# A change to a kernel

A Trainium2 kernel in raw Bass. Each change is traced through the code before it is run; then its result is given, and at the end why.

## The inputs

The reference program's inputs, by name, type and shape:

~~~text
x: float32 [64, 64, 1024]
itok_B_0_15: int32 [64]
itok_B_1_14: int32 [64]
L0_cond_weights: float32 [16, 64, 64]
L0_ffn_router_w: float32 [8, 1024]
L0_ffn_router_b: float32 [8]
L0_ffn_A: float32 [8, 16, 1024]
L0_ffn_Bm: float32 [8, 1024, 16]
L1_cond_weight: float32 [16, 1024, 1024]
L1_ffn_base_w: float32 [1024, 1024]
L1_ffn_base_b: float32 [1024]
L1_ffn_A: float32 [64, 1024]
L1_ffn_B: float32 [16, 1024, 64]
L1_ffn_router_w: float32 [16, 1024]
~~~

## The kernel

This version passes the check below. Parts that the changes do not touch are left out, as marked.

~~~python
from contextlib import ExitStack
import concourse.bass as bass
from concourse import mybir
F32 = mybir.dt.float32
F32R = mybir.dt.float32r
I32 = mybir.dt.int32
ALU = mybir.AluOpType
ACT = mybir.ActivationFunctionType
AX = mybir.AxisListType
P = 128
NB, C, D = 64, 64, 1024
KC = D // P
NW = 16
E0, R0 = 8, 16
E1, R1 = 16, 64
Z0 = E0 + E0 * R0
Z1 = R1 + E1
Z2 = 2 * R1 + E1
GB = 4
GR = GB * C
# ... lines 21 to 24 left out
SLOTS = 2 * PAIRS_MAX + 16
LATE = 6
DUMMY = NB
BIG = 3.0e38
NT = NB // 2
TOK = NB * C
NX = 2 * TOK // P + E1
# ... lines 32 to 37 stand in the diff
HRING = 8
T_LOAD, T_STORE, T_ADAPTER = 0, SLOTS, 2 * SLOTS
T_START = T_ADAPTER + NW + 1
T_ODD = T_START + NW + 2
T_USED = T_ODD + NW + 1
T_PLAN = T_USED + 1
T_ALONE = T_PLAN + NW + 1
T_BATCH = T_ALONE + SLOTS // 2
T_END = T_BATCH + NB
def finishes(i):
    direct = [KEPT + i - 1] if i else []
    away = [] if i == LAST else list(range(i * KEPT // LAST, (i + 1) * KEPT // LAST))
    return direct + away
ORDER = [t for i in range(LAST + 1) for t in finishes(i)]
def mixed(s):
    return [(FIRST + n // 16, n % 16) for n in range(s * MIXED * 16 // NX, (s + 1) * MIXED * 16 // NX)]
# ... lines 54 to 59 left out
        self.engine.wait_ge(self.sem, self.value)
def bcast(ap, axis, n):
    shape = list(ap.shape)
    shape.insert(axis, n)
    return ap.unsqueeze(axis).broadcast_to(shape)
def build(nc, xT, id0, id1, w0, p0T, rb0, b0T, w1T, baseT, q1T, bias1, out):
    acts = nc.dram_tensor("act_scratch", (2 * NB + SLOTS, P, KC * C), F32, kind="Internal").ap()
# ... lines 67 to 73 stand in the diff
            return ctx.enter_context(nc.semaphore(name))
        def sb(stack, name, shape, dt=F32):
            return stack.enter_context(nc.sbuf_tensor(name, shape, dt))
        with ExitStack() as s:
# ... lines 78 to 83 stand in the diff
        ident = sb(ctx, "ident", [P, P])
        before = sb(ctx, "before", [P, P], F32R)
        ones = sb(ctx, "ones", [P, P], F32R)
        iota = sb(ctx, "iota", [P, P])
        table = sb(ctx, "table", [1, T_END], I32)
        ids0 = sb(ctx, "ids0", [1, NB], I32)
        bias = sb(ctx, "bias", [P, KC])
        desc0 = sb(ctx, "desc0", [P, GT, E0])
        desc1 = sb(ctx, "desc1", [P, E1])
# ... lines 93 to 95 left out
        tok = sb(ctx, "tok", [P, NT])
        gate = sb(ctx, "gate", [P, 2, NT])
        slots = sb(ctx, "slots", [P, 2 * NT], I32)
        rows = sb(ctx, "rows", [P, NX], I32)
        etab = sb(ctx, "etab", [1, NX], I32)
        with ExitStack() as s:
            xg = [sb(s, f"xg{i}", [P, KC, GR]) for i in range(RING)]
            x1g = [sb(s, "x1g0", [P, GB, KC, C])]
            p0 = sb(s, "p0", [P, KC, Z0])
            w0tab = sb(s, "w0tab", [P, NW * C])
# ... lines 106 to 108 left out
            b0raw = sb(s, "b0raw", [P, D])
            q1raw = sb(s, "q1raw", [P, KC, Z1])
            idx = sb(s, "idx", [P, 1280])
        base_hi = sb(ctx, "base_hi", [P, KC, D], F32R)
        base_lo = sb(ctx, "base_lo", [P, KC, D], F32R)
        with ExitStack() as s:
            hot_a = sb(s, "hot_a", [P, 2 * NT, NX], F32R)
            hot_b = [sb(s, f"hot_b{i}", [P, 8, P], F32R) for i in range(2)]
# ... lines 117 to 123 stand in the diff
        xp_lo = sb(ctx, "xp_lo", [P, KC, P], F32R)
        xp = sb(ctx, "xp", [P, 2, 2, KC, C])
        with ExitStack() as s:
            x1g.append(sb(s, "x1g1", [P, GB, KC, C]))
        with ExitStack() as s:
            yp = sb(s, "yp", [P, D])
            yT = sb(s, "yT", [P, 2, KC, C])
        nat = [sb(ctx, f"nat{i}", [P, D]) for i in range(2)]
        with ExitStack() as s:
            b0_hi = sb(s, "b0_hi", [P, D], F32R)
            b0_lo = sb(s, "b0_lo", [P, D], F32R)
            h0_hi = sb(s, "h0_hi", [P, GR], F32R)
            h0_lo = sb(s, "h0_lo", [P, GR], F32R)
        with ExitStack() as s:
            yq_hi = sb(s, "yq_hi", [P, KC, P], F32R)
            yq_lo = sb(s, "yq_lo", [P, KC, P], F32R)
            rawb = sb(s, "rawb", [P, D])
# ... lines 141 to 143 left out
        with ExitStack() as s:
            lg = sb(s, "lg", [P, NT, E1])
            rt = sb(s, "rt", [P, 6, NT, E1])
            hot = sb(s, "hot", [P, NT, E1], F32R)
            hot_sum = sb(s, "hot_sum", [P, E1], F32R)
            etab_f = sb(s, "etab_f", [1, NX])
            rv = sb(s, "rv", [P, 9, NT])
            ev = sb(s, "ev", [P, 5, E1])
        with ExitStack() as s:
# ... lines 153 to 158 stand in the diff
        z_ps = bank(0)[:, 0:GT * Z0].rearrange("p (m z) -> p m z", m=GT)
        yz_ps = bank(1)[:, 0:GT * Z0].rearrange("p (m z) -> p m z", m=GT)
        h0T_ps = bank(2)[:, 0:GR]
        rh_ps = bank(2)[:, 0:2 * Z1]
        def hwT_ps(m):
            return bank(2 + m % 2 * 5)[:, 0:2 * P].rearrange("p (a r) -> p a r", a=2)
        def turned(f, h):
            return bank((0, 1, 2, 7)[f % 2 * 2 + h])
# ... lines 167 to 224 left out
        route_chain = sem("route_chain")
# ... lines 226 to 230 left out
        exp_lo_done = sem("exp_lo_done")
        yr_in = [sem(f"yr_in{i}") for i in range(2)]
        yh_done = sem("yh_done")
        yl_done = sem("yl_done")
        y_used = sem("y_used")
        kept_done = sem("kept_done")
        kept_out = [sem(f"kept_out{i}") for i in range(2)]
# ... lines 238 to 245 left out
        g_in = [sem(f"g_in{i}") for i in range(FRING)]
        x1t_in = [sem(f"x1t_in{i}") for i in range(FRING)]
        fin_in = [sem(f"fin_in{i}") for i in range(FRING)]
        x1b_done = sem("x1b_done")
        base_taken = sem("base_taken")
        n1_done = sem("n1_done")
        n2_done = sem("n2_done")
        ft_done = sem("ft_done")
        out_ready = sem("out_ready")
        out_stored = [sem(f"out_stored{i}") for i in range(FRING)]
# ... lines 256 to 297 left out
        nseq_ps = bank(7)[0:NW, 33:34]
        pos_ps = bank(7)[0:NB, 34:35]
        start_ps = bank(7)[0:NB, 35:35 + NW + 2]
        rows_ps = bank(7)[0:1, 64:64 + T_PLAN]
        assert 64 + T_PLAN <= 320 and 512 + T_END <= 956
        fill_ps = bank(7)[0:1, 320:320 + SLOTS]
        home_ps = bank(7)[0:NB, 416:416 + NW + 2]
        batch_ps = bank(7)[0:1, 440:440 + NB]
        block = ctx.enter_context(nc.Block())
        def w_used(e):
            return e.value_load(table[0:1, T_USED:T_USED + 1], min_val=1, max_val=NW)
        def start_of(e, u):
            return e.value_load(table[0:1, bass.ds(T_START + u, 1)], min_val=0, max_val=PAIRS_MAX)
        def xp_of(j, total, ks, b=slice(0, 2)):
            return xp[:, bass.ds(slot_of(j, total), 1), b, ks, :].rearrange("p a b i c -> p (a b) i c")
        def alone(e, j):
            return e.value_load(table[0:1, bass.ds(T_ALONE + j, 1)], min_val=0, max_val=1)
        def slot_of(j, total):
            return (j + total) % 2
        def yps_of(j, total, h):
            return psum[:, bass.ds((slot_of(j, total) * 2 + 3 + h) * 512, 512)]
        def plan_of(e, u):
            w = e.value_load(table[0:1, bass.ds(T_PLAN + u, 1)], min_val=0, max_val=(1 << 14) - 1)
# ... lines 321 to 324 left out
        def _(sp):
            def load_x(g, slot):
                sp.dma_start(xg[slot][:, :, :], xT[bass.ds(g, 1), :, :, :].rearrange("g p i r -> p (g i) r")
# ... lines 328 to 334 left out
            def store_x(g, slot):
                sp.wait_ge(x1_added, 4 * g + 4)
                sp.dma_start(x1s[bass.ds(g * GB, GB), :, :].rearrange("b p (i c) -> p b i c", c=C),
# ... lines 338 to 350 left out
            def load_pair(j):
                for h in range(2):
                    b = sp.value_load(table[0:1, bass.ds(T_LOAD + 2 * j + h, 1)], min_val=0, max_val=2 * NB + SLOTS - 1)
                    sp.dma_start(xp[:, bass.ds(slot_of(j, total), 1), h, :, :].rearrange("p a i c -> p (a i) c"),
                                 acts[bass.ds(b, 1), :, :].rearrange("b p (i c) -> p (b i) c", c=C)
                                 ).then_inc(xp_in, 16)
            def store_pair(j):
                home = [sp.value_load(table[0:1, bass.ds(T_STORE + 2 * j + h, 1)], min_val=0, max_val=NB + SLOTS - 1)
                        for h in range(2)]
                sp.wait_ge(yT_ready, 2 * j + 5)
                for h in range(2):
                    sp.dma_start(yTs[bass.ds(home[h], 1), :, :].rearrange("b p (i c) -> p (b i) c", c=C),
                                 yT[:, h, :, :]).then_inc(yT_out, 16)
                sp.wait_ge(rhl_ready, 2 * j + 5)
                for h in range(2):
                    sp.dma_start(rhs[bass.ds(home[h], 1), :, :].rearrange("b c z -> (b c) z"),
                                 rhl[h * C:(h + 1) * C, :]).then_inc(rh_out, 16)
            load_pair(1)
            sp.dma_start(rawb[:, :], baseT[0, :, :]).then_inc(rawb_in, 16)
            with sp.Fori(0, total) as j:
# ... lines 371 to 374 left out
                with sp.If(j < KC - 1):
                    chunk = baseT[bass.ds(nc.s_assert_within(j + 1, 1, KC - 1), 1), :, :].rearrange("a p d -> p (a d)")
# ... lines 377 to 379 left out
            def load_y(t):
                sp.dma_start(xp[:, t % 2, :, :, :],
                             yTs[2 * t:2 * t + 2, :, :].rearrange("b p (i c) -> p b i c", c=C)
                             ).then_inc(yr_in[t % 2], 16)
            def keep(t):
                sp.wait_ge(kept_done, 2 * t + 2)
                sp.dma_start(bas[t, :, :], nat[t % 2][:, :]).then_inc(kept_out[t % 2], 16)
            sp.wait_ge(rh_out, total * 32 + 64)
            sp.dma_start(lg[:, :, :], rhs[0:NB, :, 2 * R1:Z2].rearrange("(t h) c z -> (h c) t z", h=2)
                         ).then_inc(lg_in, 16)
            sp.wait_ge(yT_out, total * 32 + 64)
            sp.wait_ge(xp_lo_done, total * 2 + 2)
            load_y(2)
            for t in range(FIRST):
# ... lines 394 to 400 stand in the diff
                t = ORDER[f]
                if f >= FRING:
                    sp.wait_ge(out_stored[f % FRING], 32 * (f // FRING))
                for h in range(2):
                    sp.dma_start(x1t[f % FRING][:, h, :, :],
                                 x1s[bass.ds(batch_of(t, h), 1), :, :].rearrange("b p (i c) -> p (b i) c", c=C)
                                 ).then_inc(x1t_in[f % FRING], 16)
            for s in range(NX):
                sp.wait_ge(dl_dve, s + 1)
                sp.wait_ge(dl_act, s + 1)
                sp.dma_start(dls[s * P:(s + 1) * P, :], dl[s % DRING][:, :]).then_inc(dl_out[s % DRING], 16)
                for t, n in mixed(s):
# ... lines 413 to 440 stand in the diff
                if t + 2 < NT:
                    sp.wait_ge(yl_done, 4 * t)
                    load_y(t + 2)
                for _t in finishes(i):
                    store_out(f)
                    if f >= 1 and f - 1 + FRING < NT:
                        load_kept(f - 1 + FRING)
# ... lines 448 to 454 stand in the diff
            pool.iota(part_i, pattern=[[0, 1]], base=0, channel_multiplier=1).then_inc(iota_done, 1)
            pool.memset(x1g[0][0:1, 0, 0, 1:2], 0.0).then_inc(yT_out, 64)
            pool.memset(x1g[0][0:1, 0, 0, 2:3], 0.0).then_inc(rh_out, 64)
            pool.memset(x1g[0][0:1, 0, 0, 3:4], 0.0).then_inc(yp_act, 1)
            pool.memset(x1g[0][0:1, 0, 0, 4:5], 0.0).then_inc(yp_dve, 1)
            pool.memset(x1g[0][0:1, 0, 0, 5:6], 0.0).then_inc(yq_lo_done, 1)
# ... lines 461 to 469 left out
            pool.affine_select(out=ident[:, :], in_=ident[:, :], compare_op=ALU.not_equal, fill=1.0,
                               base=0, pattern=[[-1, P]], channel_multiplier=1).then_inc(ident_done, 1)
            pool.affine_select(out=xp[:, 0, 1, 0:2, :].rearrange("p i c -> p (i c)"),
                               in_=xp[:, 0, 0, 0:2, :].rearrange("p i c -> p (i c)"), compare_op=ALU.is_gt, fill=0.0,
                               base=0, pattern=[[1, P]], channel_multiplier=-1).then_inc(ident_done, 1)
# ... lines 475 to 478 left out
            def w0_block(g, slot):
                for m in range(GT):
                    for h in range(2):
                        a = pool.value_load(ids0[0:1, bass.ds(g * GB + m * 2 + h, 1)], min_val=0, max_val=NW - 1)
                        last = pool.tensor_copy(w0blk[slot][h * C:(h + 1) * C, m, h * C:(h + 1) * C],
                                                w0tab[h * C:(h + 1) * C, bass.ds(a * C, C)])
# ... lines 485 to 494 left out
            a0 = pool.value_load(table[0:1, T_ADAPTER:T_ADAPTER + 1], min_val=0, max_val=NW)
            for i in range(KC):
                pool.dma_start(raw[:, i, :], w1T[bass.ds(a0, 1), i, :, :].rearrange("a p k -> p (a k)")
# ... lines 498 to 501 left out
            with pool.Fori(1, used + 1) as u:
                a = pool.value_load(table[0:1, bass.ds(T_ADAPTER + u, 1)], min_val=0, max_val=NW)
                for i in range(KC):
                    pool.wait_ge(w_lo_done, u * KC - KC + i + 1)
                    pool.dma_start(raw[:, i, :], w1T[bass.ds(a, 1), i, :, :].rearrange("a p k -> p (a k)")
                                   ).then_inc(raw_in[i], 16)
            pool.wait_ge(rows_done, 1)
            for s in range(NX):
                if s >= HRING:
                    pool.wait_ge(hwT_done, (s - HRING) // 2 + 1)
                pool.indirect_dma_start(
                    hwn[s % HRING][:, :], None, rhs[0:NB, :, :].rearrange("b c z -> (b c) z"),
                    bass.IndirectOffsetOnAxis(ap=rows[:, s:s + 1], axis=0)).then_inc(hwn_in[s % HRING], 16)
            for a in range(DRING):
                pool.wait_ge(dl_out[a], 16 * ((NX + DRING - 1 - a) // DRING))
            for f in range(NT):
                t = ORDER[f]
                if f >= FRING:
                    pool.wait_ge(n2_done, f - FRING + 1)
                for k, g in enumerate((ga, gb)):
                    pool.indirect_dma_start(
                        g[f % FRING][:, :], None, dls[:, :],
                        bass.IndirectOffsetOnAxis(ap=slots[:, k * NT + t:k * NT + t + 1], axis=0)
                    ).then_inc(g_in[f % FRING], 16)
        @block.scalar
        def _(act):
# ... lines 528 to 530 left out
            for h in range(2):
                act.dma_start(w0tab[h * C:(h + 1) * C, :], w0).then_inc(w0_in, 16)
            act.dma_start(q1raw[:, :, :], q1T).then_inc(const_in, 16)
            act.dma_start(bias[:, :], bias1).then_inc(const_in, 16)
            def w_high(i, n_in):
                act.wait_ge(raw_in[i], n_in)
                act.activation(w_hi[:, i, :], raw[:, i, :], ACT.Copy).then_inc(w_hi_done, 1)
            def z_copy(g):
                act.wait_ge(z_done, g + 1)
                act.activation(zsb[:, :, :], z_ps, ACT.Copy).then_inc(z_copied, 1)
            def group0(g, last=False):
# ... lines 542 to 544 left out
                act.activation(h0_hi[:, :], h0T_ps, ACT.Copy).then_inc(h0_hi_done, 1)
# ... lines 546 to 549 left out
            act.activation(b0_hi[:, :], b0raw[:, :], ACT.Copy).then_inc(const_split_hi, 1)
            act.activation(q2[:, :, 0:Z1], q1raw[:, :, :], ACT.Copy).then_inc(const_split_hi, 1)
# ... lines 552 to 557 left out
            def x_high(j, half):
                ks = slice(half * KC // 2, (half + 1) * KC // 2)
# ... lines 560 to 563 left out
                act.activation(xp_hi[:, ks, :].rearrange("p i (b c) -> p b i c", b=2), xp_of(j, total, ks),
                               ACT.Copy).then_inc(xp_hi_done, 1)
            def y_copy(j, alone):
                act.wait_ge(yT_done, 2 * j + 2)
                if alone:
                    for h in range(2):
                        last = act.activation(yp[0:C, h * 512:(h + 1) * 512], yps_of(j, total, h)[C:P, :], ACT.Copy)
                    last.then_inc(yp_act, 1)
                else:
                    act.activation(yp[:, 0:512], yps_of(j, total, 0), ACT.Copy).then_inc(yp_act, 1)
            def y_turned(v, half):
                ks = slice(half * KC // 2, (half + 1) * KC // 2)
                src = bank(half)
# ... lines 577 to 579 left out
                act.activation(yq_hi[:, ks, :], src.rearrange("p (i r) -> p i r", r=P), ACT.Copy
# ... lines 581 to 583 left out
                act.activation(yT[:, :, ks, :].rearrange("p b i c -> p i b c"),
                               src.rearrange("p (i b c) -> p i b c", b=2, c=C), ACT.Copy).then_inc(yT_ready, 1)
            def base_high(j):
                with act.If(j < KC):
                    chunk = base_hi[:, bass.ds(nc.s_assert_within(j, 0, KC - 1), 1), :].rearrange("p a d -> p (a d)")
                    act.wait_ge(rawb_in, 16 * j + 16)
                    act.activation(chunk, rawb[:, :], ACT.Copy).then_inc(base_hi_done, 1)
            def rh_part(v):
                act.wait_ge(rh_done, v + 2)
                act.wait_ge(rhl_ready, 2 * v + 1)
                act.activation(rht[:, :], rh_ps[:, Z1:2 * Z1], ACT.Copy).then_inc(rht_ready, 1)
            def step(j, lone, u_next=None):
                def w_chunks(chunks):
                    if u_next is not None:
                        for i in chunks:
                            act.wait_ge(mm_done, KC * j + i + 1)
                            act.wait_ge(raw_in[i], 16 * u_next + 16)
                            act.activation(w_hi[:, i, :], raw[:, i, :], ACT.Copy).then_inc(w_hi_done, 1)
# ... lines 602 to 621 left out
            for h in range(2):
                b = act.value_load(table[0:1, T_LOAD + h:T_LOAD + h + 1], min_val=0, max_val=NB - 1)
                for s in range(2):
                    act.wait_ge(x1_out[s], (b // (2 * GB)) * 16 + 32)
                act.dma_start(xp[:, bass.ds(slot_of(0, total), 1), h, :, :].rearrange("p a i c -> p (a i) c"), x1s[bass.ds(b, 1), :, :].rearrange("b p (i c) -> p (b i) c", c=C)
# ... lines 627 to 640 left out
            def y_high(t, q):
                if q == 0:
                    if t == 1:
                        act.wait_ge(xp_in, total * 32 + 32)
                    else:
                        act.wait_ge(yr_in[t % 2], 16 * (t // 2))
                act.wait_ge(y_used, 4 * t - 3 + q)
                ks = slice(2 * q, 2 * q + 2)
                act.activation(xp_hi[:, ks, :].rearrange("p i (b c) -> p b i c", b=2), xp[:, t % 2, :, ks, :], ACT.Copy
# ... lines 650 to 659 stand in the diff
                for h in range(2):
                    ps, e = slice(h * R1, (h + 1) * R1), 2 * i + h
                    act.activation(experts[ps, e * D:(e + 1) * D], raw[ps, i, :], ACT.Copy).then_inc(exp_hi_done, 1)
            def hw_high(m):
                act.wait_ge(hwT_done, m + 1)
                if m >= 2:
                    act.wait_ge(x_done, 4 * m - 4)
                act.activation(hwh[:, m % 2, :, :], hwT_ps(m), ACT.Copy).then_inc(hwh_done, 1)
# ... lines 668 to 672 left out
                y_high(1, q)
                expert_high(2 + q)
            act.wait_ge(yT_out, total * 32 + 64)
            keep(0)
            expert_high(6)
            expert_high(7)
# ... lines 679 to 691 stand in the diff
                    act.wait_ge(dl_out[s % DRING], 16 * (s // DRING))
                act.activation(dl[s % DRING][:, 512:1024], bank(1), ACT.Copy).then_inc(dl_act, 1)
                if s % 2 == 0 and s + 2 < NX:
                    hw_high(s // 2 + 1)
                for t, n in mixed(s):
                    if n % 4 == 3:
                        y_high(t + 1, n // 4)
                    if n == 15:
                        keep(t)
            def x1_biased(f):
                act.wait_ge(x1t_in[f % FRING], 32 * (f // FRING) + 32)
                x = x1t[f % FRING]
# ... lines 704 to 707 left out
            for i in range(LAST + 1):
                t = KEPT + i
                now = finishes(i)
                for q in range(4):
                    if q < len(now):
                        x1_biased(f + q)
                    if t + 1 < NT:
# ... lines 715 to 717 left out
        def _(dve):
# ... lines 719 to 738 left out
            def index_2():
# ... lines 740 to 752 left out
                link(tt(cmp_f, cmp_f, eq_f, ALU.add))
                link(dve.reduce_sum(rank_f, cmp_f, AX.X))
                link(tt(pos_f, count_f, rank_f, ALU.subtract))
                link(ts(pos_f, pos_f, 2.0, -1.0, ALU.mult, ALU.add))
# ... lines 757 to 763 left out
            def index_3():
# ... lines 765 to 769 left out
                link(tt(home_f, home_f, q_f, ALU.add))
# ... lines 771 to 773 left out
                link(dve.scalar_tensor_tensor(out=slot_f, in0=first_f, scalar=2.0, in1=q_f,
                                              op0=ALU.mult, op1=ALU.add))
                ts(m_f, iota_f[0:NB, 0:SLOTS], slot_f, None, ALU.is_equal).then_inc(idx_dve, 1)
            def index_4():
# ... lines 778 to 780 left out
                for more, value in ((rows_f[:, T_ODD:T_USED], rows_f[:, T_START + 1:T_ODD]),
                                    (plan, rows_f[:, T_START:T_ODD - 1])):
                    link(dve.scalar_tensor_tensor(out=plan, in0=more, scalar=64.0, in1=value,
                                                  op0=ALU.mult, op1=ALU.add))
                link(ts(last_f, iota_f[0:1, 1:NW + 2], rows_f[:, T_USED:T_PLAN], 8192.0, ALU.is_equal, ALU.mult))
                link(tt(plan, plan, last_f, ALU.add))
                link(ts(rows_f[:, T_ADAPTER:T_START], rows_f[:, T_ADAPTER:T_START], float(NW), None, ALU.add))
# ... lines 788 to 849 left out
            def add_x(g, slot, part):
                if part == 0:
                    dve.wait_ge(x1_out[slot % 2], (g - slot % 2) * 8 + 16)
                for q in (2 * part, 2 * part + 1):
                    dve.wait_ge(o_done, 4 * g + q + 1)
                    ks = slice(2 * q, 2 * q + 2)
                    tt(x1g[slot % 2][:, :, ks, :].rearrange("p b i c -> p i b c"),
                       bank(3 + q).rearrange("p (i b c) -> p i b c", i=2, b=GB),
                       xg[slot][:, ks, :].rearrange("p i (b c) -> p i b c", b=GB), ALU.add).then_inc(x1_added, 1)
# ... lines 859 to 879 left out
            def w_low(n, i):
                dve.wait_ge(w_hi_done, n * KC + i + 1)
                tt(w_lo[:, i, :], raw[:, i, :], w_hi[:, i, :].bitcast(F32), ALU.subtract).then_inc(w_lo_done, 1)
# ... lines 883 to 890 left out
            def x_low(j, half, one):
                ks = slice(half * KC // 2, (half + 1) * KC // 2)
# ... lines 893 to 902 left out
            def y_copy(j, alone):
                if alone:
                    dve.wait_ge(yp_act, j + 2)
                    for h in range(2):
                        hs = slice(h * 512, (h + 1) * 512)
# ... lines 908 to 913 left out
            def y_turned(v, half):
                ks = slice(half * KC // 2, (half + 1) * KC // 2)
# ... lines 916 to 925 left out
            def rh_sum(v):
                dve.wait_ge(rht_ready, v + 1)
                dve.wait_ge(rh_out, 32 * v + 32)
                tt(rhl[:, 0:2 * R1].rearrange("p (a r) -> p a r", a=2), bcast(rh_ps[:, 0:R1], 1, 2),
                   bcast(rht[:, 0:R1], 1, 2), ALU.add).then_inc(rhl_ready, 1)
                tt(rhl[:, 2 * R1:Z2], rh_ps[:, R1:Z1], rht[:, R1:Z1], ALU.add).then_inc(rhl_ready, 1)
# ... lines 932 to 968 left out
            def y_low(t, q):
                dve.wait_ge(yh_done, 4 * t - 3 + q)
                ks = slice(2 * q, 2 * q + 2)
                tt(xp_lo[:, ks, :].rearrange("p i (b c) -> p b i c", b=2), xp[:, t % 2, :, ks, :],
                   xp_hi[:, ks, :].bitcast(F32).rearrange("p i (b c) -> p b i c", b=2), ALU.subtract
                   ).then_inc(yl_done, 1)
            def expert_low(i):
                for h in range(2):
                    ps, other, e = slice(h * R1, (h + 1) * R1), slice((1 - h) * R1, (2 - h) * R1), 2 * i + h
                    dve.wait_ge(exp_hi_done, e + 1)
                    tt(experts[other, e * D:(e + 1) * D], raw[ps, i, :], experts[ps, e * D:(e + 1) * D].bitcast(F32),
                       ALU.subtract).then_inc(exp_lo_done, 1)
# ... lines 981 to 984 left out
            g1, g2 = gate[:, 0, :], gate[:, 1, :]
            rank = bcast(desc1[:, :], 1, NT)
            def choose_first():
                dve.wait_ge(lg_in, 16)
                rl(dve.reduce_max(mx, lg[:, :, :], AX.X))
                tt(sh, lg[:, :, :], bcast(mx, 2, E1), ALU.subtract).then_inc(shift1, 1)
# ... lines 991 to 993 left out
                rl(tt(oh1, rank, bcast(k1, 2, E1), ALU.is_equal))
                rl(dve.scalar_tensor_tensor(out=sh2, in0=oh1, scalar=-BIG, in1=sh, op0=ALU.mult, op1=ALU.add))
            def choose_second():
                dve.reduce_max(m2, sh2, AX.X).then_inc(shift2, 1)
                dve.wait_ge(shift2, 1)
                rl(tt(tmp, sh2, bcast(m2, 2, E1), ALU.is_equal))
                rl(tt(tmp, tmp, rank, ALU.mult))
                rl(dve.reduce_max(k2, tmp, AX.X))
                rl(tt(oh2, rank, bcast(k2, 2, E1), ALU.is_equal))
                rl(tt(hot[:, :, :], oh1, oh2, ALU.add))
# ... lines 1004 to 1006 left out
            def weigh():
                dve.wait_ge(exp1, 2)
                rl(dve.reduce_sum(zz, ex, AX.X))
                rl(dve.scalar_tensor_tensor(out=den, in0=zz, scalar=1e-6, in1=ex2, op0=ALU.mult, op1=ALU.add))
                rl(ts(den, den, 1.0, None, ALU.add))
                rl(dve.reciprocal(g1, den))
                rl(ts(g1, g1, 0.5, None, ALU.mult))
                rl(tt(g2, g1, ex2, ALU.mult))
            def place():
                m128 = sh2[:, 0:2, :].rearrange("p a b -> p (a b)")
                more = ex.rearrange("p a b -> p (a b)").rearrange("p (e m) -> p e m", e=E1)
                tri = tmp[:, 0:E1, :]
                rl(ts(m128, iota[:, 0:NT], float(P), None, ALU.mult))
                rl(tt(tri, bcast(iota[:, 0:E1], 1, E1), bcast(iota[:, 0:E1], 2, E1), ALU.is_lt))
                dve.wait_ge(sums_done, 1)
                rl(dve.tensor_copy(count, bank(1)[:, 0:E1]))
                rl(tt(more, bcast(count, 2, NT), bcast(m128, 1, E1), ALU.is_gt))
                rl(dve.reduce_sum(tiles, more, AX.X))
                rl(tt(tri, tri, bcast(tiles, 1, E1), ALU.mult))
                rl(dve.reduce_sum(off, tri, AX.X))
                rl(ts(off_rows, off, float(P), None, ALU.mult))
                rl(tt(sh, bank(0).rearrange("p (t e) -> p t e", e=E1), bcast(off_rows, 1, NT), ALU.add))
                for hot_k, s_k, k in ((oh1, s1, 0), (oh2, s2, 1)):
                    rl(tt(tmp, hot_k, sh, ALU.mult))
                    rl(dve.reduce_sum(s_k, tmp, AX.X))
                    rl(dve.tensor_copy(slots[:, k * NT:(k + 1) * NT], s_k))
# ... lines 1033 to 1035 left out
            def tile_of_rows():
                rl(tt(hot_a[:, :, :], bcast(iota[:, 0:NX], 1, 2 * NT), bcast(place_f[:, 0, :], 2, NX), ALU.is_equal))
                for k in range(2):
                    ks = slice(k * NT, (k + 1) * NT)
                    tt(hot_a[:, ks, :], hot_a[:, ks, :].bitcast(F32), bcast(tok[:, :], 2, NX), ALU.mult
# ... lines 1041 to 1046 left out
            def expert_table():
                rl(tt(upto, off, tiles, ALU.add))
                for h in range(2):
                    n = NX // 2
                    past = rt[0:1, 0:2, :, :].rearrange("p a t e -> p (a t e)")[:, 0:n * E1].rearrange(
                        "p (s e) -> p s e", e=E1)
                    rl(tt(past, bcast(upto[0:1, :], 1, n), bcast(iota[0:1, h * n:(h + 1) * n], 2, E1), ALU.is_le))
                    rl(dve.reduce_sum(etab_f[:, h * n:(h + 1) * n], past, AX.X))
                rl(ts(etab_f[:, :], etab_f[:, :], float(E1 - 1), None, ALU.min))
                dve.tensor_copy(etab[:, :], etab_f[:, :]).then_inc(etab_ready, 1)
# ... lines 1057 to 1063 left out
            for q in range(4):
                y_low(1, q)
                expert_low(2 + q)
            y_low(2, 0)
            y_low(2, 1)
            choose_first()
            y_low(2, 2)
            y_low(2, 3)
            choose_second()
            y_low(3, 0)
            y_low(3, 1)
            expert_low(6)
            expert_low(7)
            y_low(3, 2)
            y_low(3, 3)
            weigh()
            for q in range(4):
                y_low(4, q)
            place()
            for q in range(4):
                y_low(5, q)
            tile_of_rows()
            for q in range(4):
# ... lines 1087 to 1100 stand in the diff
                    dve.wait_ge(dl_out[s % DRING], 16 * (s // DRING))
                dve.tensor_copy(dl[s % DRING][:, 0:512], bank(0)).then_inc(dl_dve, 1)
                if s % 2 == 0 and s + 2 < NX:
                    hw_low(s // 2 + 1)
                for t, n in mixed(s):
                    if n % 4 == 3:
                        y_low(t + 1, n // 4)
            def add_experts(f):
                t = ORDER[f]
# ... lines 1110 to 1119 stand in the diff
                        dve.wait_ge(ft_done, 2 * (f - FRING) + 2)
                    for h in range(2):
                        hs = slice(h * 512, (h + 1) * 512)
                        dve.scalar_tensor_tensor(out=fin[a][:, hs], in0=ga[a][:, hs], scalar=g1[:, t:t + 1],
                                                 in1=bank(3 + 2 * (t % 2) + h), op0=ALU.mult, op1=ALU.add
                                                 ).then_inc(base_taken, 1)
                    dve.wait_ge(base_taken, 2 * (t - KEPT) + 2)
                dve.scalar_tensor_tensor(out=fin[a][:, :], in0=gb[a][:, :], scalar=g2[:, t:t + 1], in1=fin[a][:, :],
                                         op0=ALU.mult, op1=ALU.add).then_inc(n2_done, 1)
            def finish(f):
                dve.wait_ge(x1b_done, f + 1)
                for h in range(2):
                    ks = slice(h * KC // 2, (h + 1) * KC // 2)
                    dve.wait_ge(ft_done, 2 * f + h + 1)
                    x = x1t[f % FRING][:, :, ks, :].rearrange("p b i c -> p i b c")
                    tt(x, turned(f, h).rearrange("p (i b c) -> p i b c", b=2, c=C), x, ALU.add).then_inc(out_ready, 1)
            f = 0
            for i in range(LAST + 1):
                t = KEPT + i
                now = finishes(i)
                for n in range(4):
                    if n < len(now):
                        add_experts(f + n)
                    if t + 1 < NT:
                        y_low(t + 1, n)
# ... lines 1145 to 1148 left out
        def _(pe):
            mm = pe.matmul
            def index_sums(n):
# ... lines 1152 to 1154 left out
                elif n == 2:
# ... lines 1156 to 1158 left out
                elif n == 3:
# ... lines 1160 to 1194 left out
            def group0(g, slot, last_group=False):
# ... lines 1196 to 1206 left out
                for q in range(4):
                    if not (isinstance(g, int) and g == 0):
                        pe.wait_ge(x1_added, 4 * g + q - 3)
                    for i in (2 * q, 2 * q + 1):
                        o = bank(3 + q)[:, (i % 2) * GR:(i % 2 + 1) * GR]
# ... lines 1212 to 1251 left out
            def y_of_pair(j, n_w, two):
                for i in range(KC):
# ... lines 1254 to 1256 left out
                    for h in range(2):
                        hs = slice(h * 512, (h + 1) * 512)
                        yps = yps_of(j, total, h)
                        if two:
                            last = split_product(yps, xp_hi[:, i, :], xp_lo[:, i, :],
                                                 w_hi[:, i, hs], w_lo[:, i, hs], i == 0, i == KC - 1)
                        else:
                            mm(yps, xp_hi[:, i, :], w_hi[:, i, hs], start=i == 0, stop=False,
                               skip_group_check=True)
                            last = mm(yps, xp_hi[:, i, :], w_lo[:, i, hs], start=False, stop=i == KC - 1,
# ... lines 1267 to 1275 left out
            with pe.Fori(0, used) as u:
                first, end, _edge, lone = plan_of(pe, u)
                with pe.Fori(first, end) as j:
                    with pe.If(j == lone):
                        y_of_pair(j, u * KC, False)
                    with pe.Else():
# ... lines 1282 to 1288 stand in the diff
                    else:
                        pe.wait_ge(base_taken, 2 * (t - 2 - KEPT) + 2)
# ... lines 1291 to 1298 stand in the diff
                if n % 4 == 3:
                    last.then_inc(y_used, 1)
            def rank_sums():
                pe.wait_ge(hot_ready, 1)
                mm(bank(0), before[:, :], hot[:, :, :].rearrange("p t e -> p (t e)"), start=True, stop=False,
                   skip_group_check=True)
                for t in range(NT - 1):
                    mm(bank(0)[:, (t + 1) * E1:NT * E1].rearrange("p (t e) -> p t e", e=E1), ones[:, :],
                       bcast(hot[:, t, :], 1, NT - 1 - t), start=False, stop=t == NT - 2, skip_group_check=True)
                mm(bank(1)[:, 0:E1], ones[:, :], hot_sum[:, :], start=True, stop=True).then_inc(sums_done, 1)
            def row_sums(n):
# ... lines 1310 to 1312 left out
                for i in range(8):
                    kt = 8 * n + i
                    last = mm(bank(7)[:, 0:NX], hot_b[n % 2][:, i, :], hot_a[:, kt, :], start=kt == 0,
                              stop=kt == 2 * NT - 1, skip_group_check=True)
                last.then_inc(hot_b_used, 1)
            def turn_hw(m):
                if m >= 2:
                    pe.wait_ge(hwl_done, m - 1)
                for a in range(2):
                    s = 2 * m + a
# ... lines 1323 to 1330 stand in the diff
                        pe.wait_ge(dl_act if h else dl_dve, s)
                    m = experts[:, bass.ds(e * D + h * 512, 512)]
                    mm(bank(h), hwh[:, s // 2 % 2, s % 2, :], m, start=True, stop=False, skip_group_check=True)
                    mm(bank(h), hwl[:, s // 2 % 2, s % 2, :], m, start=False, stop=True, skip_group_check=True
                       ).then_inc(x_done, 1)
            def turn_out(f):
                pe.wait_ge(n2_done, f + 1)
# ... lines 1338 to 1343 stand in the diff
                        last.then_inc(ft_done, 1)
            for t in range(FIRST):
                for n in range(16):
                    base_part(t, n)
                    if t == 0 and n == 1:
                        turn(total)
                    if t == 0 and n == 5:
# ... lines 1351 to 1363 stand in the diff
                    turn_hw(s // 2 + 1)
            f = 0
            for i in range(LAST):
                now = finishes(i)
                for n in range(16):
                    base_part(KEPT + i, n)
# ... lines 1370 to 1373 left out
def kernel(**inputs):
# ... lines 1375 to 1379 left out
    experts_b = a["L1_ffn_B"].transpose(0, 2, 1).reshape(1, E1 * R1, D)
    adapters = a["L1_cond_weight"].transpose(0, 2, 1)
    arrays = {
# ... lines 1383 to 1385 left out
        "w0": a["L0_cond_weights"].transpose(1, 0, 2).reshape(C, NW * C),
        "p0T": chunked(np.concatenate([a["L0_ffn_router_w"], a["L0_ffn_A"].reshape(E0 * R0, D)]).T),
        "rb0": a["L0_ffn_router_b"],
        "b0T": a["L0_ffn_Bm"].transpose(0, 2, 1).reshape(E0 * R0, D),
        "w1T": np.concatenate([adapters, experts_b]).reshape(NW + 1, KC, P, D),
        "baseT": a["L1_ffn_base_w"].T.reshape(KC, P, D),
# ... lines 1392 to 1396 left out
    for name, array in arrays.items():
        array = np.ascontiguousarray(array)
        feeds[name] = array
        args.append(nc.dram_tensor(name, array.shape, mybir.dt.from_np(array.dtype), kind="ExternalInput").ap())
    out = nc.dram_tensor("out", (NB, P, KC * C), F32, kind="ExternalOutput").ap()
    build(nc, *args, out)
    got = run_bass_kernel_spmd(nc, [feeds], core_ids=[0]).results[0]["out"]
    return got.reshape(NB, P, KC, C).transpose(0, 3, 2, 1).reshape(NB, C, D)
~~~

## The check

Each version is built for the chip and then run in the instruction-level simulator with its race detector on. The run must end, and the outputs must be finite and agree with the reference within bounds. A version can fail by a data race, a semaphore race, a deadlock, NaN or inf, wrong values, a read of memory that it has not written, or a refusal by the build. The simulator fills memory that was never written with NaN and refuses most reads of bytes that still belong to an earlier tile. The race detector takes semaphore waits and drains, with what follows from them, as order. Queue order serves between TensorE's matmuls and transposes, except in the row-tile case below; on another engine it does not order a compute instruction's write after an earlier compute instruction's read, whatever the distance. It also counts as data races, when nothing orders them, two engines on one PSUM bank and 32-partition quadrant, reads included; two matmuls from different row tiles of one tiling mode into one bank and quadrant; and two Pool instructions in which different Q7 cores both read or both write the same 16 partitions, the cores being counted from each operand's start partition. A wait on an engine's compute instruction covers its earlier compute instructions. Most reads of SBUF or PSUM bytes last written under another tensor's name are refused, padding included.

## Change 1, to the kernel above

~~~diff
--- before.py
+++ after.py
@@ -32,6 +32,8 @@
 FIRST = 8
 MIXED = 5
 KEPT = FIRST + MIXED
+HELD = 4
+FAR = KEPT - HELD - 2
 LAST = NT - KEPT
 DRING = 4
 FRING = 4
@@ -67,7 +69,7 @@
     x1s, yTs = acts[0:NB, :, :], acts[NB:2 * NB + SLOTS, :, :]
     rhs = nc.dram_tensor("rh_scratch", (NB + SLOTS, C, Z2), F32, kind="Internal").ap()
     dls = nc.dram_tensor("delta_scratch", (NX * P, D), F32, kind="Internal").ap()
-    bas = nc.dram_tensor("base_scratch", (KEPT, P, D), F32, kind="Internal").ap()
+    bas = nc.dram_tensor("base_scratch", (FAR, P, D), F32, kind="Internal").ap()
     ctx = ExitStack()
     with ctx:
         def sem(name):
@@ -78,6 +80,7 @@
             ga = [sb(s, f"ga{i}", [P, D]) for i in range(FRING)]
             gb = [sb(s, f"gb{i}", [P, D]) for i in range(FRING)]
             fin = [sb(s, f"fin{i}", [P, D]) for i in range(FRING)]
+            x1t = [sb(s, f"x1t{i}", [P, 2, KC, C]) for i in range(FRING)]
         w = sb(ctx, "w", [P, 2, KC, D], F32R)
         w_hi, w_lo = w[:, 0, :, :], w[:, 1, :, :]
         experts = w[:, :, :, :].rearrange("p a k d -> p (a k d)")
@@ -117,7 +120,7 @@
             place_i = sb(s, "place_i", [P, 2, 2 * NT], I32)
             place_f = sb(s, "place_f", [P, 2, 2 * NT])
         with ExitStack() as s:
-            x1t = [sb(s, f"x1t{i}", [P, 2, KC, C]) for i in range(FRING)]
+            held = [sb(s, f"held{i}", [P, D]) for i in range(HELD)]
             dl = [sb(s, f"dl{i}", [P, D]) for i in range(DRING)]
         raw = sb(ctx, "raw", [P, KC, D])
         xp_hi = sb(ctx, "xp_hi", [P, KC, P], F32R)
@@ -153,6 +156,8 @@
             hwn = [sb(s, f"hwn{i}", [P, Z2]) for i in range(HRING)]
             hwh = sb(s, "hwh", [P, 2, 2, P], F32R)
             hwl = sb(s, "hwl", [P, 2, 2, P], F32R)
+        def kept_home(t):
+            return held[t - FAR] if FAR <= t < FAR + HELD else nat[t % 2]
         psum = ctx.enter_context(nc.psum_tensor("psum", [P, 8 * 512], F32))
         def bank(i, n=1):
             return psum[:, i * 512:(i + n) * 512]
@@ -394,7 +399,8 @@
                 if t > 0:
                     sp.wait_ge(yl_done, 4 * t)
                     load_y(t + 2)
-                keep(t)
+                if t < FAR:
+                    keep(t)
             def batch_of(t, h):
                 return sp.value_load(table[0:1, T_BATCH + 2 * t + h:T_BATCH + 2 * t + h + 1], min_val=0, max_val=NB - 1)
             def load_x1(f):
@@ -413,28 +419,34 @@
                     if n == 1:
                         sp.wait_ge(yl_done, 4 * t)
                         load_y(t + 2)
-                    if n == 3 and t > FIRST:
-                        keep(t - 1)
-                if s % 8 == 5 and s // 8 < FRING:
-                    load_x1(s // 8)
-            keep(KEPT - 1)
             sp.wait_ge(x_done, 2 * NX)
             def load_kept(f):
                 t = ORDER[f]
-                if t < KEPT:
+                if t < FAR:
                     if f >= FRING:
                         sp.wait_ge(ft_done, 2 * (f - FRING) + 2)
                     for a in range(2):
-                        sp.wait_ge(kept_out[a], 16 * ((KEPT + 1 - a) // 2))
+                        sp.wait_ge(kept_out[a], 16 * ((FAR + 1 - a) // 2))
                     sp.dma_start(fin[f % FRING][:, :], bas[t, :, :]).then_inc(fin_in[f % FRING], 16)
             def store_out(f):
                 t = ORDER[f]
+                if f == NT - 1:
+                    for q in range(2):
+                        ks = slice(q * KC // 2, (q + 1) * KC // 2)
+                        sp.wait_ge(out_ready, 2 * f + q + 1)
+                        for h in range(2):
+                            sp.dma_start(
+                                out[bass.ds(batch_of(t, h), 1), :, q * 256:(q + 1) * 256].rearrange("b p r -> p (b r)"),
+                                x1t[f % FRING][:, h, ks, :].rearrange("p i c -> p (i c)")
+                            ).then_inc(out_stored[f % FRING], 16)
+                    return
                 sp.wait_ge(out_ready, 2 * f + 2)
                 for h in range(2):
                     sp.dma_start(out[bass.ds(batch_of(t, h), 1), :, :].rearrange("b p (i c) -> p (b i) c", c=C),
                                  x1t[f % FRING][:, h, :, :]).then_inc(out_stored[f % FRING], 16)
             for f in range(FRING):
                 load_kept(f)
+                load_x1(f)
             f = 0
             for i in range(LAST + 1):
                 t = KEPT + i
@@ -448,7 +460,7 @@
                         load_x1(f - 1 + FRING)
                     f += 1
             for a in range(FRING):
-                sp.wait_ge(out_stored[a], 32 * (NT // FRING))
+                sp.wait_ge(out_stored[a], 32 * (NT // FRING + a // (FRING - 1)))
         @block.gpsimd
         def _(pool):
             pool.iota(iota_i, pattern=[[1, P]], base=0, channel_multiplier=0).then_inc(iota_done, 1)
@@ -650,10 +662,11 @@
                                ).then_inc(yh_done, 1)
             def keep(t):
                 act.wait_ge(y_used, 4 * t + 4)
-                if t >= 2:
-                    act.wait_ge(kept_out[t % 2], 16 * (t // 2))
+                home = kept_home(t)
+                if home is nat[t % 2] and t >= 2:
+                    act.wait_ge(kept_out[t % 2], 16 * min(t // 2, (FAR + 1 - t % 2) // 2))
                 for h in range(2):
-                    act.activation(nat[t % 2][:, h * 512:(h + 1) * 512], bank(3 + 2 * (t % 2) + h), ACT.Copy
+                    act.activation(home[:, h * 512:(h + 1) * 512], bank(3 + 2 * (t % 2) + h), ACT.Copy
                                    ).then_inc(kept_done, 1)
             def expert_high(i):
                 act.wait_ge(raw_in[i], used * 16 + 16)
@@ -679,13 +692,14 @@
             for t in range(2, FIRST + 1):
                 for q in range(4):
                     y_high(t, q)
+                    if t == FIRST and q == 2:
+                        hw_high(0)
                 keep(t - 1)
                 if t == 3:
                     act.wait_ge(shift1, 1)
                     act.activation(rt[:, 1, :, :], rt[:, 0, :, :], ACT.Exp).then_inc(exp1, 1)
                     act.wait_ge(shift2, 1)
                     act.activation(rv[:, 4, :], rv[:, 2, :], ACT.Exp).then_inc(exp1, 1)
-            hw_high(0)
             for s in range(NX):
                 act.wait_ge(x_done, 2 * s + 2)
                 if s >= DRING:
@@ -1087,14 +1101,16 @@
                 y_low(6, q)
             for n in range(8):
                 row_of_rows(n)
+                if n == 4:
+                    expert_table()
                 if n % 2 == 1:
                     y_low(7, n // 2)
-            expert_table()
             dve.wait_ge(hot_b_used, 8)
             dve.tensor_copy(rows[:, :], bank(7)[:, 0:NX]).then_inc(rows_done, 1)
-            for q in range(4):
+            for q in range(3):
                 y_low(8, q)
             hw_low(0)
+            y_low(8, 3)
             for s in range(NX):
                 dve.wait_ge(x_done, 2 * s + 1)
                 if s >= DRING:
@@ -1110,10 +1126,29 @@
                 a = f % FRING
                 dve.wait_ge(g_in[a], 32 * (f // FRING) + 32)
                 if t < KEPT:
-                    dve.wait_ge(fin_in[a], 16 * sum(ORDER[i] < KEPT for i in range(a, f + 1, FRING)))
-                    dve.scalar_tensor_tensor(out=fin[a][:, :], in0=ga[a][:, :], scalar=g1[:, t:t + 1], in1=fin[a][:, :],
+                    if t < FAR:
+                        dve.wait_ge(fin_in[a], 16 * sum(ORDER[i] < FAR for i in range(a, f + 1, FRING)))
+                        base = fin[a][:, :]
+                    else:
+                        dve.wait_ge(kept_done, 2 * t + 2)
+                        if f >= FRING:
+                            dve.wait_ge(ft_done, 2 * (f - FRING) + 2)
+                        base = kept_home(t)[:, :]
+                    dve.scalar_tensor_tensor(out=fin[a][:, :], in0=ga[a][:, :], scalar=g1[:, t:t + 1], in1=base,
                                              op0=ALU.mult, op1=ALU.add).then_inc(n1_done, 1)
                     dve.wait_ge(n1_done, sum(i < KEPT for i in ORDER[:f + 1]))
+                elif t == NT - 1:
+                    dve.wait_ge(ft_done, 2 * (f - FRING) + 2)
+                    for h in range(2):
+                        hs = slice(h * 512, (h + 1) * 512)
+                        dve.wait_ge(y_used, 4 * t + 2 * h + 2)
+                        dve.scalar_tensor_tensor(out=fin[a][:, hs], in0=ga[a][:, hs], scalar=g1[:, t:t + 1],
+                                                 in1=bank(3 + 2 * (t % 2) + h), op0=ALU.mult, op1=ALU.add
+                                                 ).then_inc(base_taken, 1)
+                        dve.wait_ge(base_taken, 2 * (t - KEPT) + h + 1)
+                        dve.scalar_tensor_tensor(out=fin[a][:, hs], in0=gb[a][:, hs], scalar=g2[:, t:t + 1],
+                                                 in1=fin[a][:, hs], op0=ALU.mult, op1=ALU.add).then_inc(n2_done, 1)
+                    return
                 else:
                     dve.wait_ge(y_used, 4 * t + 4)
                     if f >= FRING:
@@ -1282,7 +1317,7 @@
                         y_of_pair(j, u * KC, True)
             pe.wait_ge(base_lo_done, KC + 1)
             def base_part(t, n):
-                k, h = n // 2, n % 2
+                k, h = (n % KC, n // KC) if t == NT - 1 else (n // 2, n % 2)
                 if n == 0 and t >= 2:
                     if t - 2 < KEPT:
                         pe.wait_ge(kept_done, 2 * t - 2)
@@ -1291,8 +1326,8 @@
                 if t == 0:
                     if n % 8 == 0:
                         pe.wait_ge(xp_lo_done, total * 2 + n // 8 + 1)
-                elif n % 4 == 0:
-                    pe.wait_ge(yl_done, 4 * t - 3 + n // 4)
+                elif h == 0 and k % 2 == 0:
+                    pe.wait_ge(yl_done, 4 * t - 3 + k // 2)
                 hs = slice(h * 512, (h + 1) * 512)
                 last = split_product(bank(3 + 2 * (t % 2) + h), xp_hi[:, k, :], xp_lo[:, k, :],
                                      base_hi[:, k, hs], base_lo[:, k, hs], k == 0, k == KC - 1)
@@ -1323,8 +1358,9 @@
                     pe.wait_ge(hwn_in[s % HRING], 16 * (s // HRING) + 16)
                     last = pe.transpose(hwT_ps(m)[:, a, :], hwn[s % HRING][:, 0:2 * R1], ident[:, :])
                 last.then_inc(hwT_done, 1)
-            def expert(s):
-                e = pe.value_load(etab[0:1, s:s + 1], min_val=0, max_val=E1 - 1)
+            def expert_of(s):
+                return pe.value_load(etab[0:1, s:s + 1], min_val=0, max_val=E1 - 1)
+            def expert(s, e):
                 pe.wait_ge(hwl_done, s // 2 + 1)
                 for h in range(2):
                     if s > 0:
@@ -1338,6 +1374,8 @@
                 if f >= 2:
                     pe.wait_ge(out_ready, 2 * f - 2)
                 for i in range(KC):
+                    if f == NT - 1 and i == KC // 2:
+                        pe.wait_ge(n2_done, NT + 1)
                     last = pe.transpose(turned(f, i // 4)[:, (i % 4) * P:(i % 4 + 1) * P],
                                         fin[f % FRING][:, i * P:(i + 1) * P], ident[:, :])
                     if i % 4 == 3:
@@ -1351,13 +1389,17 @@
                         rh_of(total)
                     if t == FIRST - 2 and n % 2 == 1:
                         row_sums(n // 2)
+                    if t == FIRST - 1 and n == 12:
+                        turn_hw(0)
                 if t == 2:
                     rank_sums()
             pe.wait_ge(etab_ready, 1)
             pe.wait_ge(exp_lo_done, E1)
-            turn_hw(0)
+            e = expert_of(0)
             for s in range(NX):
-                expert(s)
+                expert(s, e)
+                if s + 1 < NX:
+                    e = expert_of(s + 1)
                 for t, n in mixed(s):
                     base_part(t, n)
                 if s % 2 == 0 and s + 2 < NX:
~~~

### Trace

1. Hunks in order.
- HELD=4 and FAR=13-4-2=7 are new; `bas` shrinks to 7 tiles.
- `x1t` moves into the stack of `ga/gb/fin`. `held` takes its old place before `dl`. `kept_home` picks `held[t-7]` for t=7..10, else `nat[t%2]`.
- SP: `keep` only for t<FAR; the mixed-phase `keep` and `load_x1` go; `load_x1` follows the `x_done` wait; the last store is halved; the final `out_stored` wait changes.
- ACT: `keep` uses `home`; `hw_high(0)` moves between `y_high(8,2)` and `y_high(8,3)`.
- DVE: `expert_table` moves to n==4; `hw_low(0)` goes before `y_low(8,3)`; `add_experts` gains a held path and a split path for t=31.
- PE: t=31 runs h outermost; `turn_hw(0)` moves to t=7, n=12; `expert_of` is loaded one step ahead; `turn_out(31)` waits in the middle.

2. Space for `x1t`. `ga`, `gb` and `fin` are 12 tiles of 4096 B = 49152 B. Four `x1t` of 2·8·64·4=4096 B add 16384 B, making 65536 B. `w` holds 2·8·1024·4=65536 B, so the stack ends exactly where `w` ends and `ident` is not touched. `x1t` therefore lies on experts 12 to 15. Could its load hit experts still being read? `load_x1(f)` now stands after `sp.wait_ge(x_done, 2 * NX)`; NX=80 and each expert increments twice, so 160 is the last expert matmul. The ACT and DVE writes of experts precede PE through `exp_lo_done`. Later loads stay behind `out_stored`.

3. `held` is 4·4096 B, the size of the removed `x1t`, so `dl` keeps its address. After that stack closes, `raw` takes the same bytes (32 KiB), and `hot_a` (64·80·4=20480 B) also lies under all of `held`. First write: `keep(7)` waits `y_used` 32, from `base_part(7,15)`. PE issued all `row_sums` at t=6, and the Trainium skill's TensorE page says matmuls complete in program order. So the `hot_a` reads are over, and the DVE writes before them too. The `raw` readers precede `hot_a`: `expert_low(7)` comes before `tile_of_rows` on DVE and waits for `exp_hi_done`. DVE reads `held` after `kept_done` 2t+2, under the name ACT wrote.

4. Does `nat` lose a guard? SP stores t=0..6: four on `kept_out[0]`, three on `kept_out[1]`. ACT at t=11 waits 16·min(5,3)=48, and t=12 waits 16·min(6,4)=64, both attainable and final. At t=2 the value is 16 and at t=6 it is 48, as needed. After t=12 nothing rewrites `nat`, so the direct DVE read is safe. `load_kept` waits 64 and 48, which agree with the stores.

5. The held path of `add_experts`. ORDER begins 13, 0, 14, 1, 15, 16, 2 and ends with 31; kept tiles stay ascending. For t=7..12 SP loads nothing, and `fin_in` counts ORDER<FAR in slot a, matching `load_kept`. DVE writes `fin[a]` after `ft_done` 2(f-4)+2, so PE has read the old value, and that also covers DVE's earlier accesses. Does that first write to `fin` trample an expert? `g_in` depends on Pool having waited every `dl_out`, hence all `x_done`. `n1_done` still counts every t<KEPT.

6. Final tile, t=31, f=31. PE now has n=0..7 with h=0 and k=0..7, and n=8..15 with h=1. `y_used` rises to 125, 126, 127, 128. DVE waits 126 for h=0 and 128 for h=1: complete halves. The `yl_done` wait at h=0, k even is 121+k/2; for other t it equals the old n%4 test. While DVE reads bank 5, PE writes bank 6: different banks.

7. `base_taken`: tiles 13..30 give 36; t=31 waits 37, then 38, and increments just before each. `n2_done` ends at 33; `turn_out(31)` waits 32, then 33 at i=4. The first four transposes read `fin` columns 0..511 while DVE writes 512..1023. Can that cycle? `base_part(31)` is in loop i=18 and does not need f=31, and `ft_done` 56 is tile f=27, turned before. Transposes go to bank 2, then 7, and `finish` reads each after its own `ft_done`.

8. The split store waits `out_ready` 63 and 64. It reads 256 contiguous columns of `x1t[3]` while DVE writes the other chunks; `out` columns match. Four DMAs add 64, so `out_stored[3]` ends at 7·32+64=288, equal to 32·(8+1). Other slots end at 256.

9. Early head transpose, followed for deadlock. PE at t=7, n=12 needs `yl_done` 28, from `y_low(7,3)`. `turn_hw(0)` needs `hwn_in`, hence `rows_done`. DVE reaches that after `hot_b_used` 8, given at t=6, and needs nothing from tile 8. ACT does `y_high(8,2)` on `y_used` 31 (n=11), then `hw_high(0)`, then `y_high(8,3)` on 32. PE n=13..15 does not need ACT. DVE does `y_low(8,2)`, `hw_low(0)`, `y_low(8,3)`, the same order as ACT. No cycle.

10. Bank 2 at that moment: its last users are the reads of what `rh_of` wrote. DVE's `rh_sum` waits `rht_ready`, and `hwn_in` follows `rows_done` on DVE, so the printed reads are ordered. Neighbouring `base_part` writes use banks 3 to 6. `hwh` lies on `rt`; ACT's write follows the same `rows_done` chain, which follows `expert_table`. The body of `hw_low` and the tail of PE are left out.

11. `expert_table` at n==4 reads `off`, `tiles` and `iota`, made by `place`, and scribbles on `rt[0:1,0:2]`. The ACT reader of `rt` ended before `weigh` through `exp1`; `rl` chains the rest. The body of `row_of_rows` is left out, but its visible product is `hot_b`, in other bytes. It still precedes `rows_done`, so `hwn` does not land early. `expert_of(0)` follows `etab_ready`; each later `e` is read after its predecessor's use is issued, so `expert(s, e)` gets index s.

12. Weighing: no fault was found. The riskiest access is ACT's `keep(7)` into `held[0]` over `hot_a`; `act.wait_ge(y_used, 4 * t + 4)` behind PE's `row_sums` closes it. Remaining doubt lies in the unseen bodies and register use. The forecast is that the version passes.

Verdict before the run: it passes the check (chance of passing: 85 in 100).

### Result

The version passed the check. It also gave the right result on a Trainium2 chip.

## Why change 1 passed

A near version failed with a data race:

~~~text
RaceCondition: Single-core race (core 0)
WRITE(raw) without proper synchronization with prior op WRITE(hot_a) which is DVE instruction #917, but this WRITE is only synchronized with DVE instructions through #916.
Prior Instruction I-7163 : DVE TensorTensor out=[dt.float32r@hot_a_set:[[5120, 128], [1, 5120]]] in=[dt.float32@iota_set:[[128, 128], [0, 64], [1, 80]], dt.float32@place_f_set:[[128, 128], [1, 64], [0, 80]]] op=AluOpType.is_equal  update:S[route_chain]++1
[cut]
~~~

From that version to this one (the hunks that bear on the fault; 5 others are left out):

~~~diff
--- before.py
+++ after.py
@@ -33,5 +33,6 @@
 MIXED = 5
 KEPT = FIRST + MIXED
-FAR = KEPT - KC
+HELD = 4
+FAR = KEPT - HELD - 2
 LAST = NT - KEPT
 DRING = 4
@@ -119,5 +121,5 @@
             place_f = sb(s, "place_f", [P, 2, 2 * NT])
         with ExitStack() as s:
-            x1t = [sb(s, f"x1t{i}", [P, 2, KC, C]) for i in range(FRING)]
+            held = [sb(s, f"held{i}", [P, D]) for i in range(HELD)]
             dl = [sb(s, f"dl{i}", [P, D]) for i in range(DRING)]
         raw = sb(ctx, "raw", [P, KC, D])
@@ -155,4 +157,6 @@
             hwh = sb(s, "hwh", [P, 2, 2, P], F32R)
             hwl = sb(s, "hwl", [P, 2, 2, P], F32R)
+        def kept_home(t):
+            return held[t - FAR] if FAR <= t < FAR + HELD else nat[t % 2]
         psum = ctx.enter_context(nc.psum_tensor("psum", [P, 8 * 512], F32))
         def bank(i, n=1):
@@ -660,9 +663,7 @@
             def keep(t):
                 act.wait_ge(y_used, 4 * t + 4)
-                if t == FAR:
-                    act.wait_ge(exp_lo_done, E1)
-                elif 2 <= t < FAR:
-                    act.wait_ge(kept_out[t % 2], 16 * (t // 2))
-                home = nat[t % 2][:, :] if t < FAR else raw[:, t - FAR, :]
+                home = kept_home(t)
+                if home is nat[t % 2] and t >= 2:
+                    act.wait_ge(kept_out[t % 2], 16 * min(t // 2, (FAR + 1 - t % 2) // 2))
                 for h in range(2):
                     act.activation(home[:, h * 512:(h + 1) * 512], bank(3 + 2 * (t % 2) + h), ACT.Copy
~~~

The easiest place to break is ACT's first copy of a kept tile into memory that still serves as `hot_a`. `held` takes bytes under `hot_a` (4·4096 = 16384 of its 20480 B per partition).

The near version had `FAR = KEPT - KC`, which is 5, and sent tile 5 to `raw[:, t - FAR, :]`. Its `keep(5)` waits `y_used` 24. That needs `base_part(5, 12)`, which waits `yl_done` 4·5-3+3 = 20, given by `y_low(5, 3)`. The next DVE work is `tile_of_rows()`, whose first `tt` writes `hot_a`: #917 in the message. So #916 is likely `y_low(5, 3)`, and `exp_lo_done` comes from still earlier DVE work.

`FAR = KEPT - HELD - 2` gives 7, and `kept_home` leaves tiles 5 and 6 in `nat`. The first `held` write, `keep(7)`, waits `y_used` 32. `base_part(7, 12)` then waits `yl_done` 28 from `y_low(7, 3)`, which DVE issues after `tile_of_rows()`. By the check's rule, a wait on an engine's compute instruction covers its earlier compute instructions. PE's reads of `hot_a` in `row_sums`, at t = 6, precede that `y_used` increment on PE. The line that holds is thus `act.wait_ge(y_used, 4 * t + 4)`, with 7 as the first held tile.

The trace in hindsight. The decisive step is 3, repeated in 12: it picked `keep(7)` over `hot_a` and the `y_used` wait, the pair whose earlier form raced. It reached the DVE writes through `row_sums`, whose opening wait is in left-out lines; the printed `yl_done` 28 path closes them as well.

Recounted and agreeing: `kept_out` 48 and 64, `base_taken` 36 then 37 and 38, `n2_done` 33, `out_stored` 288 and 256. No step fails, apart from a slip in step 11: `place` makes `off` and `tiles` but only reads `iota`, which changes nothing.

Step 10 left the body of `hw_low` and the tail of PE open, and step 11 the body of `row_of_rows`. The pass settles these doubts for this build under the checker; the chip run gave the right result.

To carry over. When a result is parked in a buffer that shares bytes with a scratch tensor, find the first tile parked there and check that the waits before its write reach past the last write and read of the scratch; starting two tiles earlier can put the same wait ahead of the scratch's first write.
